# A change to a kernel

A Trainium2 kernel in raw Bass. Each change is traced through the code before it is run; then its result is given, and at the end why.

## The inputs

From the reference program:

~~~python
kernel_name = 'mk_decoder_postln_d1_seqx_r8_0944d7'
~~~

The reference program's inputs, by name, type and shape:

~~~text
x: float32 [4, 256, 256]
ctx_1024: float32 [4, 256, 128]
L0_attn_wq: float32 [256, 256]
L0_attn_bq: float32 [256]
L0_attn_wk: float32 [256, 256]
L0_attn_bk: float32 [256]
L0_attn_wv: float32 [256, 256]
L0_attn_bv: float32 [256]
L0_attn_wg: float32 [256, 256]
L0_attn_bg: float32 [256]
L0_attn_wo: float32 [256, 256]
L0_attn_bo: float32 [256]
L0_attn_gn_w: float32 [256]
L0_attn_gn_b: float32 [256]
L0_attn_gamma: float32 [16]
L0_xattn_in_proj_w: float32 [256, 128]
L0_xattn_conv_w: float32 [256, 4]
L0_xattn_conv_b: float32 [256]
L0_xattn_x_proj_w: float32 [40, 256]
L0_xattn_dt_proj_w: float32 [256, 8]
L0_xattn_dt_proj_b: float32 [256]
L0_xattn_A_log: float32 [256, 16]
L0_xattn_D: float32 [256]
L0_ffn_Wg: float32 [8, 256]
L0_ffn_W1: float32 [896, 256]
L0_ffn_W2: float32 [256, 896]
L0_ffn_W3: float32 [896, 256]
L0_ffn_A1: float32 [8, 32, 256]
L0_ffn_B1: float32 [8, 896, 32]
L0_ffn_A2: float32 [8, 32, 896]
L0_ffn_B2: float32 [8, 256, 32]
L0_ffn_A3: float32 [8, 32, 256]
L0_ffn_B3: float32 [8, 896, 32]
~~~

## The kernel

This version passes the check below. Parts that the changes do not touch are left out, as marked.

~~~python
import concourse.bass as bass
from concourse import mybir
from contextlib import ExitStack
B, S, H = 4, 256, 256
P = 128
NT, NH2 = S // P, H // P
HEADS, DH = 16, 16
GH = P // DH
DI, DS, DR, DC = 256, 16, 8, 4
E, R, F = 8, 32, 896
FM = F // P
EPS = 1e-5
# ... lines 13 to 21 left out
for _n, _w in (("bq", 2), ("bk", 2), ("bg", 2), ("gnw", 2), ("gnb", 2), ("cw", 2 * DC), ("cb", 2),
# ... lines 23 to 37 left out
PER = dict(
# ... lines 39 to 43 left out
    kv_ready=1, sc_ready=8, av_done=4, gn_step=12, gn_pow=1, ro_lin=2, ro_ready=1, xb_ready=1,
# ... lines 45 to 47 left out
    xl_ready=1, am_ready=4, amh_ready=4, aml_ready=4,
# ... lines 49 to 58 left out
GEN_END = [("sc_ready", i + 1) for i in range(8)] + [("gn_step", 6), ("gn_step", 9), ("r1_ready", 1), ("zT_ready", 1)]
# ... lines 60 to 96 left out
def decoder_layer(nc, x, xT, ctxT, vec, rows, gamma, wattn, wssm, wdt, wroute, wff, wsp, out):
# ... lines 98 to 102 left out
    with ExitStack() as ctx:
# ... lines 104 to 127 left out
        def v_(name):
            a, b_ = VEC[name]
            return vec_sb[:, a:b_]
# ... lines 131 to 183 left out
        gavg = sb("gavg", P, 2, 2)
        gsq = sb("gsq", P, 2)
        gvar = sb("gvar", P, 2)
        grs = sb("grs", P, 2)
        gscale = sb("gscale", P, 2)
        gms = sb("gms", P, 2)
        gshift = sb("gshift", P, 2)
# ... lines 191 to 260 left out
        sem = {n: ctx.enter_context(nc.semaphore(n)) for n in PER}
# ... lines 262 to 280 left out
        def need(eng, name, b, n):
            value = (GEN_BASE[b] if name == "gen_filled" else b * PER[name]) + n
            if value > 0:
                eng.wait_ge(sem[name], value + (name in GIVEN))
# ... lines 285 to 416 left out
            spread(B - 1)
            store(B - 1)
            need(sp, "y_out", B, 0)
        @block.gpsimd
        def _(pool):
            pc = sem["pool_const"]
            pool.memset(ident[:], 0.0).then_inc(pc, 1)
            pool.memset(xpad[:], 0.0).then_inc(pc, 1)
            pool.wait_ge(pc, 1)
            pool.affine_select(out=ident[:], in_=ident[:], compare_op=ALU.not_equal, fill=1.0, base=0,
                               pattern=[[-1, P]], channel_multiplier=1).then_inc(pc, 1)
            pool.memset(headblk[:], 1.0).then_inc(pc, 1)
            pool.memset(mhalf[:], -0.5).then_inc(pc, 1)
            pool.memset(decay[:], 0.0).then_inc(pc, 1)
            pool.wait_ge(pc, 4)
            blk = headblk[:].rearrange("p (g r) -> p g r", r=DH)
            pool.affine_select(out=blk, in_=blk, compare_op=ALU.is_ge, fill=0.0, base=0,
                               pattern=[[-DH, GH], [0, DH]], channel_multiplier=1).then_inc(pc, 1)
            pool.memset(spread_raw, 0.0).then_inc(pc, 1)
            pool.wait_ge(pc, 8)
            pool.affine_select(out=blk, in_=blk, compare_op=ALU.is_ge, fill=0.0, base=DH - 1,
                               pattern=[[DH, GH], [0, DH]], channel_multiplier=-1).then_inc(pc, 1)
            pool.memset(vpad[:], 0.0).then_inc(pc, 1)
            pool.memset(geps[:], 0.0).then_inc(pc, 1)
            for e_ in range(E):
                pool.memset(slots8[:, e_:e_ + 1], float(E - e_)).then_inc(pc, 1)
            for i in range(6):
                view = spread_raw[:, min(i, 4) * P:(min(i, 4) + 1) * P].rearrange("q (e r) -> q e r", r=R)
                step, base = (-1, -(E * (i // 2) + 4 * (i % 2))) if i < 4 else (0, -(2 * E + i - 4))
                if i == 5:
                    pool.wait_ge(pc, 16 + E)
                pool.affine_select(out=view, in_=view, compare_op=ALU.not_equal, fill=1.0, base=base,
                                   pattern=[[step, 4], [0, R]], channel_multiplier=1).then_inc(pc, 1)
            pool.wait_ge(pc, 17 + E)
            pool.tensor_scalar_mul(headavg[:], headblk[:], 1.0 / DH).then_inc(pc, 1)
            def drive_unit(b, i):
                j, c = i % 2, i // 2
                if i == 0:
                    need(pool, "du_ready", b, 1)
                if j == 0:
                    need(pool, f"b_in{c % 2}", b - 1, 16 * (c // 2 + 1))
                if i >= RING:
                    need(pool, "y_part", b, i - RING + 2)
                pool.tensor_tensor(ring[:, i % RING], du[:, j].unsqueeze(1).broadcast_to([P, UN, S]),
                                   brow[:, c % 2], ALU.mult).then_inc(sem["drive_ready"], 1)
            def times_c(b, i):
                j, c = i % 2, i // 2
                need(pool, f"c_in{c % 2}", b - 1, 16 * (c // 2 + 1))
                need(pool, "state_ready", b, i + 1)
                need(pool, "out_ready", b, i)
                unit = ring[:, i % RING]
                pool.tensor_tensor(unit, unit, crow[:, c % 2], ALU.mult).then_inc(sem["out_ready"], 1)
            def split_high(c):
                if c == 0:
                    pool.wait_ge(sem["w_raw0"], 16)
                pool.tensor_copy(wflat[:, 0, 0, c * BLOCK:(c + 1) * BLOCK], raw_block(0, c)).then_inc(sem["pool_high"], 1)
            def split_low(w, c):
                cs = slice(c * BLOCK, (c + 1) * BLOCK)
                name, at = HIGH_SEM[w]
                pool.wait_ge(sem[name], at + c + 1)
                pool.tensor_tensor(wflat[:, 1, w, cs], raw_block(w, c), wflat[:, 0, w, cs], ALU.subtract
                                   ).then_inc(sem["w_low"], 1)
            def decayed_queries(b):
                need(pool, "q_ready", b, 2)
                if b == 0:
                    pool.wait_ge(sem["mask_ready"], MASKS)
                pool.tensor_tensor(qd[:], q_sb[:, :, P:], qdec[:], ALU.mult).then_inc(sem["qd_ready"], 1)
            def bias(b):
                need(pool, "xn_in", b, 16)
                if b == 0:
                    pool.wait_ge(sem["w_rows"], 16)
                pool.tensor_tensor(xb[:], xn_sb[:], bo_row.unsqueeze(1).broadcast_to([P, NT, H]), ALU.add
                                   ).then_inc(sem["xb_ready"], 1)
            def root(b, src, dst, ready, n, done):
                need(pool, ready, b, n)
                pool.tensor_tensor(dst[:], src[:], mhalf[:], ALU.pow).then_inc(sem[done], 1)
            def first_times_c(b, i):
                j, c = i % 2, i // 2
                if c in (0, 2):
                    pool.wait_ge(sem[f"c_first{c // 2}"], 16)
# ... lines 497 to 502 stand in the diff
                pool.tensor_tensor(ro[:], rlin[:], gate[:], ALU.mult).then_inc(sem["ro_ready"], 1)
            def first(b, nb):
                need(pool, "u_ready", b, 1)
                bias(b)
                split_high(0)
                split_high(1)
                need(pool, "dt_step", b, 4)
                split_high(2)
                split_high(3)
                decayed_queries(b)
                split_low(0, 0)
                split_low(0, 1)
                for i in range(UNITS):
# ... lines 516 to 521 stand in the diff
                        root(b, ve, rs, "r1_ready", 7, "r1_pow")
                    if i in LOW_POOL:
                        split_low(*LOW_POOL[i])
                root(b, ve, rs, "r2_ready", 9, "r2_pow")
            def stage(b, fb, nb):
# ... lines 527 to 534 stand in the diff
                    drive_unit(b, 1)
                    decayed_queries(b)
                need(pool, "am_ready", fb, 4)
                pool.tensor_tensor(mkT[:, 1], mkT[:, 0], mkT[:, 1], ALU.add).then_inc(sem["mk1_ready"], 1)
                for n, (m, k) in enumerate(MAIN):
# ... lines 540 to 545 stand in the diff
                            root(b, ve, rs, "r1_ready", 7, "r1_pow")
                        for i in SCANS[n]:
                            if i + 2 < UNITS:
                                drive_unit(b, i + 2)
                            if i in ON_POOL:
# ... lines 551 to 556 stand in the diff
                        need(pool, "q3_ready", fb, n + 1)
                        need(pool, "xs_used", fb, max(n - 3, 0))
                        need(pool, "xsum_ready", fb, MAIN[n - 4][0] + 1 if n >= 4 else 0)
                        pool.tensor_tensor(xs[:, n % 4], fq[:, m % 2], ratioT[:], ALU.mult).then_inc(sem["xs_ready"], 1)
                        early = MAIN.index((m, 0))
                        need(pool, "xs_ready", fb, m + 1)
                        if b is not None and m == 0:
                            need(pool, "gate_ready", b, 1)
                        if b is not None and m == 2:
                            need(pool, "av_done", b, 4)
                        pool.tensor_tensor(xsums[m], xs[:, early % 4], xs[:, n % 4], ALU.add
                                           ).then_inc(sem["xsum_ready"], 1)
                    if b is not None and n == 13:
                        root(b, ve, rs, "r2_ready", 9, "r2_pow")
                if b is None:
                    root(fb, ve3, rs3, "r3_ready", 8, "r3_pow")
            pool.wait_ge(pc, CONSTS)
            batches(pool, first, stage)
        @block.scalar
        def _(act):
            act.dma_start(ctx_sb[:], ctxT[0]).then_inc(sem["ctx_in"], 16)
            act.dma_start(gamma_b[:], gamma.partition_broadcast(P)).then_inc(sem["w_gamma"], 16)
            act.dma_start(wattn_sb[:, 0], wattn[:, 0:2 * H].rearrange("p (k n) -> p k n", k=2)).then_inc(sem["w_q"], 16)
            act.wait_ge(sem["w_vec"], 16)
            act.activation(nega[:], v_("alog").rearrange("p (j n) -> p j n", j=2), ACT.Exp).then_inc(sem["act_const"], 1)
            act.wait_ge(sem["dve_const"], 3)
            act.wait_ge(sem["pool_const"], PADDED)
            def decays(b, i):
                j, c = i % 2, i // 2
                if i == 0:
                    need(act, "dt_step", b, 4)
                to = decay_of(b, i)
                if b == 0 or i not in BANKED:
                    need(act, "state_ready", b, {9: 4, 12: 5, 14: 10}.get(i, max(i - 1, 0)) if b > 0 else max(i - 1, 0))
                elif i == BANKED[0]:
                    need(act, "sc_ready", b, 8)
                else:
                    need(act, "out_ready", b, max(k for k in BANKED if k < i) + 1)
                if b > 0 and i in BANKED:
                    act.activation(to[:, :, 0:1], mhalf[:].unsqueeze(2), ACT.Copy, scale=0.0)
                for n in range(UN):
                    s_ = c * UN + n
                    act.activation(to[:, n, 1:], delta[:, j, 1:], ACT.Exp, scale=nega[:, j, s_:s_ + 1]
                                   ).then_inc(sem["decay_ready"], 1)
            def bank(b, name):
                i = g_sc(b) + G_Z if name == "Z" else order(b).index(name)
                need(act, "gen_filled", b, i + 1)
                return v3(gen[gen_at(b, i)][:], S)
            def conv_input(b):
                g = bank(b, "IN")
                need(act, "drive_ready", b, 0)
                for j in range(2):
                    if j == 1:
                        act.activation(xpad[:, :, DC - 1:], g, ACT.Copy).then_inc(sem["conv_in"], 1)
                    act.activation(cv[:, j], g[:, j], ACT.Identity, bias=cbh[:, j:j + 1],
                                   scale=cwh[:, j, DC - 1:DC]).then_inc(sem["conv_in"], 1)
            def conv_tanh(b):
                need(act, "conv_step", b, 6)
                act.activation(cth, cv[:], ACT.Tanh).then_inc(sem["conv_tanh"], 1)
            def queries(b):
                g = bank(b, "Q")
                need(act, "qd_ready", b, 0)
                for t in range(2):
                    act.activation(q_sb[:, t], g[:, t], ACT.Identity, bias=v_("bq")[:, t:t + 1]).then_inc(sem["q_ready"], 1)
            def keys(b):
                if b == 0:
                    act.wait_ge(sem["head_filled"], H_K)
                    g = xf[1]
                else:
                    g = bank(b, "K")
                for t in range(2):
                    act.activation(kT[:, t], g[:, t], ACT.Identity, bias=v_("bk")[:, t:t + 1]).then_inc(sem["k_ready"], 1)
            def low_rank(b):
                g = bank(b, "DBL")
                need(act, "bc_out", b, 0)
                act.activation(dbl[:], g[0:DR + 2 * DS, 0], ACT.Copy).then_inc(sem["dbl_ready"], 1)
            def positive(b, g):
                for j in range(2):
                    act.activation(dt_pos[:, j], g[:, j], ACT.Relu, bias=v_("dtb")[:, j:j + 1]).then_inc(sem["dt_parts"], 1)
            def softplus(b):
                softplus_exp(b)
                softplus_log(b)
            def softplus_exp(b):
                g = bank(b, "DT")
                for j in range(2):
                    act.activation(dt_abs[:, j], g[:, j], ACT.Abs, bias=v_("dtb")[:, j:j + 1]).then_inc(sem["dt_parts"], 1)
                need(act, "dt_parts", b, 2)
                act.activation(dt_e, dt_abs[:], ACT.Exp, scale=-1.0).then_inc(sem["dt_exp"], 1)
            def softplus_log(b):
                need(act, "dt_exp", b, 1)
                act.activation(dt_ln[:], dt_e, ACT.Ln, bias=1.0).then_inc(sem["dt_log"], 1)
            def gate_linear(b):
# ... lines 649 to 654 left out
                for t in range(2):
                    act.activation(glin[:, t], g[:, t], ACT.Identity, bias=bgh[:, t:t + 1], scale=0.5
# ... lines 657 to 663 left out
            def start_y(b):
                for j in range(2):
                    act.activation(yT[:, j], u[:, j], ACT.Copy, scale=v_("D")[:, j:j + 1]).then_inc(sem["y_init"], 1)
# ... lines 667 to 669 left out
            def normed(b, src, dst, ready, done):
                need(act, ready, b, 1)
                for t in range(NT):
                    act.activation(dst[:, t], src[:, t], ACT.Identity, bias=nm[:, t:t + 1], scale=rs[:, t:t + 1]
                                   ).then_inc(sem[done], 1)
            def am_high(fb, which):
                for i in which:
                    need(act, "am_ready", fb, i + 1)
# ... lines 678 to 712 left out
            def spare(s):
# ... lines 714 to 717 left out
                if kind == "K":
# ... lines 719 to 721 left out
                    for t in range(2):
                        act.activation(spare_k[:, t], g[:, t], ACT.Identity, bias=v_("bk")[:, t:t + 1]
                                       ).then_inc(sem["spare_k_ready"], 1)
                else:
                    if turn:
                        act.wait_ge(sem["g_out"], 16)
                    for t in range(2):
                        act.activation(spare_g[:, t], g[:, t], ACT.Identity, bias=bgh[:, t:t + 1], scale=0.5
                                       ).then_inc(sem["spare_g_ready"], 1)
            def norm_lin(b):
                need(act, "gn_step", b, 12)
                for t in range(2):
                    act.activation(rlin[:, t], ret[:, t], ACT.Identity, bias=gshift[:, t:t + 1],
                                   scale=gscale[:, t:t + 1]).then_inc(sem["ro_lin"], 1)
# ... lines 736 to 852 left out
            def stage(b, fb, nb):
                later(b, fb)
                for n in range(len(MAIN)):
# ... lines 856 to 869 left out
                    if n == 10 and b is not None and fb > 0:
                        need(act, "r3_shift", fb - 1, 1)
                        for t in range(NT):
                            act.activation(yo[:, t], r3[:, t], ACT.Identity, bias=nm3[:, t:t + 1], scale=rs3[:, t:t + 1]
# ... lines 874 to 883 left out
        def _(pe):
# ... lines 885 to 1069 left out
            def shrink(fb, n):
# ... lines 1071 to 1075 left out
                if n == 0:
                    need(pe, "am_ready", fb, 4)
# ... lines 1078 to 1140 left out
            def group_mean(b):
                gen_free(b, g_sc(b) + G_MEAN)
                need(pe, "gn_step", b, 5)
                mm(gen[gen_at(b, g_sc(b) + G_MEAN)][:, 0:4], headavg[:], gmv[:].rearrange("p t s -> p (t s)"), start=True, stop=True
                   ).then_inc(sem["gen_filled"], 1)
            def group_var(b):
                gen_free(b, g_sc(b) + G_VAR)
                need(pe, "gn_step", b, 8)
# ... lines 1149 to 1358 left out
        def _(dve):
            dc = sem["dve_const"]
            dve.wait_ge(sem["w_vec"], 16)
            dve.tensor_scalar(bgh[:], v_("bg"), 0.5, None, ALU.mult).then_inc(dc, 1)
            dve.tensor_scalar(cwh[:].rearrange("p j k -> p (j k)"), v_("cw"), 0.5, None, ALU.mult).then_inc(dc, 1)
            dve.tensor_scalar(cbh[:], v_("cb"), 0.5, None, ALU.mult).then_inc(dc, 1)
# ... lines 1365 to 1432 left out
            def positive(b):
# ... lines 1434 to 1436 left out
                for j in range(2):
                    dve.tensor_scalar(dt_pos[:, j], g[:, j], v_("dtb")[:, j:j + 1], 0.0, ALU.add, ALU.max
                                      ).then_inc(sem["dt_parts"], 1)
            def step_small(b):
# ... lines 1441 to 1443 left out
                dve.tensor_tensor(dt_w[:], dt_e, dt_w[:], ALU.subtract).then_inc(sem["dt_step"], 1)
# ... lines 1445 to 1479 left out
                if i - 1 in ON_POOL:
                    need(dve, "out_ready", b, i)
                unit = ring[:, i % RING]
                dve.tensor_tensor(unit, decay_of(b, i) if i in BANKED else unit, crow[:, c % 2], ALU.mult
                                  ).then_inc(sem["out_ready"], 1)
            def decayed(b, i):
                need(dve, "gen_filled", b, g_sc(b) + i + 1)
                need(dve, "av_done", b, i // 2)
                dve.tensor_tensor(sc[:, i % 2].rearrange("p (c a) i -> p c a i", c=2),
                                  gen[gen_at(b, g_sc(b) + i)][:].rearrange("p (c a i) -> p c a i", c=2, a=2),
                                  dmask[:, 2 * i:2 * i + 2].unsqueeze(1).broadcast_to([P, 2, 2, P]),
                                  ALU.mult).then_inc(sem["sc_ready"], 1)
            def masked_inputs(fb, which):
                for i in which:
                    slot = AM_ORDER[i]
                    need(dve, "mk_ready", fb, max(slot % 2, i) + 1 if i < 2 else slot % 2 + 1)
                    if i == 0 and fb == 0:
                        need(dve, "gate_lin", 1, 2)
                    if i >= 2:
                        need(dve, "aml_ready", fb, i - 1)
                    dve.tensor_tensor(am_of(fb, slot)[:], a2p[slot // 2][:], mkT[:, slot % 2], ALU.mult
                                      ).then_inc(sem["am_ready"], 1)
            def low_inputs(fb, which):
                for i in which:
                    need(dve, "amh_ready", fb, i + 1)
                    slot = AM_ORDER[i]
                    dve.tensor_tensor(am[:, 1, slot], am_of(fb, slot)[:], am[:, 0, slot], ALU.subtract
                                      ).then_inc(sem["aml_ready"], 1)
            def norm_stats(b, src, st_, mv_, ve_, ready, n):
                need(dve, ready, b, n)
                for t in range(NT):
                    dve.bn_stats(st_[:, t], src[:, t]).then_inc(sem[ready], 1)
                need(dve, ready, b, n + 2)
                dve.memset(ve_[:], EPS).then_inc(sem[ready], 1)
                for t in range(NT):
                    dve.bn_aggr(mv_[:, t], st_[:, t]).then_inc(sem[ready], 1)
                need(dve, ready, b, n + 5)
                dve.tensor_tensor(ve_[:], mv_[:, :, 1], ve_[:], ALU.add).then_inc(sem[ready], 1)
            def norm_shift(b, mv_, rs_, nm_, pow_, done):
                need(dve, pow_, b, 1)
                dve.scalar_tensor_tensor(nm_[:], mv_[:, :, 0], -1.0, rs_[:], ALU.mult, ALU.mult).then_inc(sem[done], 1)
            def norm_apply(b, src, mv_, rs_, dst, pow_, done):
                need(dve, pow_, b, 1)
                for t in range(NT):
                    dve.tensor_scalar(dst[:, t], src[:, t], mv_[:, t, 0:1], rs_[:, t:t + 1], ALU.subtract, ALU.mult
                                      ).then_inc(sem[done], 1)
            def first_scan(b, i):
                flat = lambda ap: ap.rearrange("p n t -> p (n t)")
                need(dve, "decay_ready", b, UN * (i + 1))
                need(dve, "drive_ready", b, i + 1)
                if i >= RING:
                    need(dve, "y_part", b, i - RING + 2)
                dve.tensor_tensor_scan(flat(ring[:, i % RING]), flat(decay[:, i % 2]), flat(drives[i % 3][:]), 0.0,
                                       ALU.mult, ALU.add).then_inc(sem["state_ready"], 1)
            def first(b, nb):
                conv(b)
                masks(10, HEADS)
                dve.wait_ge(sem["mask_ready"], HEADS)
                dve.wait_ge(sem["w_rows"], 16)
                dve.wait_ge(sem["pool_const"], CONSTS)
                token_values(b)
                query_decays()
                token_keys(b)
                positive(b)
                step_small(b)
                step_sum(b)
                need(dve, "dt_step", b, 4)
                dve.tensor_tensor(du[:], delta[:], u[:], ALU.mult).then_inc(sem["du_ready"], 1)
                chunk_state(b)
                decayed(b, 0)
                decayed(b, 1)
                for i in range(UNITS):
                    first_scan(b, i)
                    if 1 <= i <= 3:
                        decayed(b, 2 * i)
                        decayed(b, 2 * i + 1)
                    if i == 4:
                        group_stats(b)
                        gate_silu(b)
                    if i == 5:
# ... lines 1560 to 1567 stand in the diff
                        attended(b, first_r1)
                    if i == 13:
                        norm_shift(b, mv, rs, nm, "r1_pow", "r1_shift")
                    if i in SPARE_DVE:
                        spare_values(SPARE_DVE[i])
                z_gate(b)
                need(dve, "decay_ready", b, 2 * DS)
                crossed(b)
                norm_stats(b, r2, st, mv, ve, "r2_ready", 3)
                norm_shift(b, mv, rs, nm, "r2_pow", "r2_shift")
                seam(b, nb)
            def seam(b, nb):
                if nb is not None:
                    conv(nb)
                need(dve, "x2T_ready", b, 2)
                dve.tensor_tensor(x2s[:, 1], xf[XF_BANK[X_X2]][:], x2s[:, 0], ALU.subtract).then_inc(sem["xl_ready"], 1)
                route(b, 0)
                route(b, 1)
            def end_sum(fb):
                need(dve, "down_done", fb, 2)
                need(dve, "keep_ready", fb, 1)
                for t in range(NT):
                    dve.scalar_tensor_tensor(r3[:, t], ret[:, t], share[:, t:t + 1], keep[:, t], ALU.mult, ALU.add
                                             ).then_inc(sem["r3_ready"], 1)
            def later(b, fb):
                if fb > 0:
                    end_sum(fb - 1)
                if b == 1:
                    for c in range(1, PER_W):
                        split_low(2, c)
                    gate_silu(b)
                if b is not None:
                    step_small(b)
                if fb > 0 and b is None:
                    norm_stats(fb - 1, r3, st3, mv3, ve3, "r3_ready", 2)
                if fb > 0 and b is None:
                    norm_apply(fb - 1, r3, mv3, rs3, yo, "r3_pow", "y_ready")
                need(dve, "a_filled", fb, 2)
                dve.wait_ge(sem["w_low"], BLOCKS - PER_W + 1)
                masked_inputs(fb, (0, 1))
                if b == 1:
                    step_sum(b)
                    token_values(b)
                if b is not None:
                    token_keys(b)
                if b is not None and fb > 0:
                    step_add(b)
                low_inputs(fb, (0, 1))
                if b is not None:
                    chunk_state(b)
                if b is not None and fb > 0:
                    step_last(b)
                masked_inputs(fb, (2, 3))
                if b is not None:
                    gated_block(fb, 0)
                low_inputs(fb, (2, 3))
                if b is not None:
                    decayed(b, 0)
                    decayed(b, 1)
                    gated_block(fb, 1)
            def last_norm(fb):
                need(dve, "r3_pow", fb, 1)
                dve.scalar_tensor_tensor(nm3[:], mv3[:, :, 0], -1.0, rs3[:], ALU.mult, ALU.mult
                                         ).then_inc(sem["r3_shift"], 1)
            def group_stats(b):
                need(dve, "av_done", b, 4)
                for t in range(2):
                    dve.bn_stats(gst[:, t], ret[:, t]).then_inc(sem["gn_step"], 1)
                need(dve, "gn_step", b, 2)
                dve.memset(geps[:, :, 1], EPS).then_inc(sem["gn_step"], 1)
                for t in range(2):
                    dve.bn_aggr(gmv[:, t], gst[:, t]).then_inc(sem["gn_step"], 1)
            def group_mean(b):
                need(dve, "gen_filled", b, g_sc(b) + G_MEAN + 1)
                dve.tensor_tensor(gavg[:], gen[gen_at(b, g_sc(b) + G_MEAN)][:, 0:4].rearrange("p (t s) -> p t s", t=2), geps[:],
                                  ALU.add).then_inc(sem["gn_step"], 1)
                need(dve, "gn_step", b, 6)
                dve.tensor_tensor(gdev[:], gmv[:, :, 0], gavg[:, :, 0], ALU.subtract).then_inc(sem["gn_step"], 1)
                need(dve, "gn_step", b, 7)
                dve.tensor_tensor(gsq[:], gdev[:], gdev[:], ALU.mult).then_inc(sem["gn_step"], 1)
# ... lines 1648 to 1660 stand in the diff
                dve.tensor_tensor(r1[:], g, xb[:], ALU.add).then_inc(sem["r1_ready"], 1)
                norm_stats(b, r1, st, mv, ve, "r1_ready", 1)
            def z_gate(b):
                need(dve, "z_tanh", b, 1)
                dve.scalar_tensor_tensor(zs[:], zth[:], 1.0, x1[:], ALU.add, ALU.mult).then_inc(sem["r2_ready"], 1)
            def crossed(b):
                need(dve, "y_part", b, UNITS + 1)
                need(dve, "zT_ready", b, 1)
                dve.tensor_tensor(r2[:], acc[:], zT[:], ALU.mult).then_inc(sem["r2_ready"], 1)
                need(dve, "r2_ready", b, 2)
                dve.tensor_tensor(r2[:], r2[:], x1[:], ALU.add).then_inc(sem["r2_ready"], 1)
            def split_high(w, c):
                if c == 0:
                    dve.wait_ge(sem[f"w_raw{w}"], 16)
                dve.tensor_copy(wflat[:, 0, w, c * BLOCK:(c + 1) * BLOCK], raw_block(w, c)
                                ).then_inc(sem[HIGH_SEM[w][0]], 1)
            def split_low(w, c):
                cs = slice(c * BLOCK, (c + 1) * BLOCK)
                name, at = HIGH_SEM[w]
                dve.wait_ge(sem[name], at + c + 1)
                dve.tensor_tensor(wflat[:, 1, w, cs], raw_block(w, c), wflat[:, 0, w, cs], ALU.subtract
                                  ).then_inc(sem["dve_low"], 1)
            def gated_block(fb, n):
                o = xf[xf_bank(fb, X_MAIN + n)]
                need(dve, "th_ready", fb, n + 1)
                dve.scalar_tensor_tensor(fs[:, n % 2], fth[:, n % 2], 1.0, o[:, 0], ALU.add, ALU.mult
                                         ).then_inc(sem["s_ready"], 1)
                need(dve, "s_ready", fb, n + 1)
                m, k = MAIN[n]
                if k == 0:
                    need(dve, "xs_used", fb, max(n - 3, 0))
                    need(dve, "xsum_ready", fb, MAIN[n - 4][0] + 1 if n >= 4 else 0)
                    product = xs[:, n % 4]
                else:
                    need(dve, "xs_ready", fb, max(m - 1, 0))
                    product = fq[:, m % 2]
                dve.tensor_tensor(product, fs[:, n % 2], o[:, 1], ALU.mult).then_inc(sem["q3_ready"], 1)
            def stage(b, fb, nb):
                later(b, fb)
                for n in range(len(MAIN)):
                    units = SCANS[n] if b is not None else []
                    if b is not None and n in (3, 4):
                        decayed(b, 2 * n - 2)
                        decayed(b, 2 * n - 1)
                    if b is not None and n == 2:
                        gated_block(fb, n)
                        if b > 1:
                            gate_silu(b)
                    if units:
                        scan(b, units[0])
                    last = n == 11
                    if units and not last:
                        times_c(b, units[0])
                    if b is not None and n == 1:
                        decayed(b, 2)
                        decayed(b, 3)
                    if b is not None and n == 7 and fb > 0:
                        norm_stats(fb - 1, r3, st3, mv3, ve3, "r3_ready", 2)
                    if b is not None and n == 9 and fb > 0:
                        last_norm(fb - 1)
                    if b is None or n > 2:
                        gated_block(fb, n)
                    if units and last:
                        norm_shift(b, mv, rs, nm, "r1_pow", "r1_shift")
                    if b is not None and n == 12:
                        times_c(b, UNITS - 1)
                    for i in units[1:]:
                        scan(b, i)
                        times_c(b, i)
                    if b is not None:
                        if n == 4:
                            group_stats(b)
                        if n == 5:
# ... lines 1734 to 1741 stand in the diff
                        if n == 12:
                            z_gate(b)
                        if n == 13:
                            crossed(b)
                            second_input(fb, 0)
                            norm_stats(b, r2, st, mv, ve, "r2_ready", 3)
                    elif n == 13:
                        second_input(fb, 0)
                if b is not None:
                    norm_shift(b, mv, rs, nm, "r2_pow", "r2_shift")
                second_input(fb, 1)
                need(dve, "a2_ready", fb, 2)
                dve.tensor_tensor(a2m[:, 0], a2m[:, 0], a2m[:, 1], ALU.add).then_inc(sem["a2_ready"], 1)
                route(fb, 2)
                if b is not None:
                    seam(b, nb)
                else:
                    end_sum(fb)
                    norm_stats(fb, r3, st3, mv3, ve3, "r3_ready", 2)
                    norm_apply(fb, r3, mv3, rs3, yo, "r3_pow", "y_ready")
            def second_input(fb, k):
                need(dve, "xs_used", fb, len(MAIN) - 1 + k)
                need(dve, "mk1_ready", fb, 1)
                dve.tensor_tensor(a2m[:, k], a2p[k][:], mkT[:, k], ALU.mult).then_inc(sem["a2_ready"], 1)
            def route(b, part_):
                step = [(0, 4, 16)[part_]]
                def did(ins):
                    step[0] += 1
                    ins.then_inc(sem["rt_step"], 1)
                    need(dve, "rt_step", b, step[0])
                wide = lambda ap: ap.unsqueeze(2).broadcast_to([P, NT, E])
                slots = slots8[:].unsqueeze(1).broadcast_to([P, NT, E])
                if part_ == 0:
                    need(dve, "xf_filled", b, X_LG + 1)
                    logits = xf[XF_BANK[X_LG]][:, 0, 0:NT * E].rearrange("p (t e) -> p t e", t=NT)
                    did(dve.tensor_reduce(t1[:], logits, AX.X, ALU.max))
                    dve.tensor_tensor(lg[:], logits, wide(t1[:]), ALU.subtract).then_inc(sem["lg_ready"], 1)
                    need(dve, "lg_ready", b, 1)
                    did(dve.scalar_tensor_tensor(eq[:], lg[:], 0.0, slots, ALU.is_equal, ALU.mult))
                    did(dve.tensor_reduce(t1[:], eq[:], AX.X, ALU.max))
                    did(dve.tensor_tensor(mk0, eq[:], wide(t1[:]), ALU.is_equal))
                if part_ == 1:
                    need(dve, "lg_exp", b, 1)
                    did(dve.tensor_reduce(top[:, :, 0], le[:], AX.X, ALU.max))
                    did(dve.scalar_tensor_tensor(pr[:], mk0, -4.0, le[:], ALU.mult, ALU.add))
                    did(dve.tensor_reduce(top[:, :, 1], pr[:], AX.X, ALU.max))
                    did(dve.tensor_tensor(eq[:], pr[:], wide(top[:, :, 1]), ALU.is_equal))
                    did(dve.tensor_tensor(eq[:], eq[:], slots, ALU.mult))
                    did(dve.tensor_reduce(t1[:], eq[:], AX.X, ALU.max))
                    did(dve.tensor_tensor(mk1[:], eq[:], wide(t1[:]), ALU.is_equal))
                    did(dve.tensor_tensor(md, mk1[:], mk0, ALU.subtract))
                    did(dve.reciprocal(t2[:], top[:, :, 0]))
                    did(dve.tensor_tensor(ratio[:], top[:, :, 1], t2[:], ALU.mult))
                    did(dve.tensor_copy(ratio_high.bitcast(f32r), ratio[:]))
                    did(dve.tensor_tensor(ratio_low, ratio[:], ratio_high, ALU.subtract))
                if part_ == 2:
                    did(dve.tensor_tensor(t1[:], top[:, :, 0], top[:, :, 1], ALU.add))
                    did(dve.reciprocal(t2[:], t1[:]))
                    did(dve.scalar_tensor_tensor(share[:], top[:, :, 0], 0.5, t2[:], ALU.mult, ALU.mult))
            batches(dve, first, stage)
def kernel(**inputs):
    import numpy as np
    import concourse.bacc as bacc
    from concourse import mybir
    from concourse.bass_utils import run_bass_kernel_spmd
    a = {k: np.asarray(v) for k, v in inputs.items()}
    g = lambda n: a["L0_" + n]
    def cols(m):
        m = m.reshape(m.shape[0], -1)
        return m.reshape(-1, P, m.shape[1]).transpose(1, 0, 2).reshape(P, -1)
    flatT = lambda m: m.reshape(-1, m.shape[-1]).T
    vecs = np.concatenate([cols(g(n)) for n in ("attn_bq", "attn_bk", "attn_bg", "attn_gn_w", "attn_gn_b", "xattn_conv_w",
                                                "xattn_conv_b", "xattn_dt_proj_b", "xattn_D", "xattn_A_log")], axis=1)
    rows = np.stack([g("attn_bv"), g("attn_bo")])
    wattn = np.concatenate([cols(g(n)) for n in ("attn_wq", "attn_wk", "attn_wv", "attn_wg", "attn_wo")], axis=1)
    wssm = np.concatenate([flatT(g("xattn_in_proj_w")), cols(flatT(g("xattn_x_proj_w")))], axis=1)
    lora = lambda m: m.transpose(0, 2, 1).reshape(E * R, -1)
    wff = np.concatenate([cols(m) for m in (
        flatT(g("ffn_A1")), flatT(g("ffn_A3")), flatT(g("ffn_A2")), flatT(g("ffn_W2")), lora(g("ffn_B2")))], axis=1)
    x = a["x"]
# ... lines 1822 to 1836 left out
~~~

## The check

Each version is built for the chip and then run in the instruction-level simulator with its race detector on. The run must end, and the outputs must be finite and agree with the reference within bounds. A version can fail by a data race, a semaphore race, a deadlock, NaN or inf, wrong values, a read of memory that it has not written, or a refusal by the build. The simulator fills memory that was never written with NaN and refuses most reads of bytes that still belong to an earlier tile.

## Change 1, to the kernel above

~~~diff
--- before.py
+++ after.py
@@ -497,6 +497,13 @@
                 need(pool, "state_ready", b, i + 1)
                 unit = ring[:, i % RING]
                 pool.tensor_tensor(unit, unit, first_c[:, c * UN:(c + 1) * UN], ALU.mult).then_inc(sem["out_ready"], 1)
+            def group_scale(b):
+                need(pool, "gn_pow", b, 1)
+                pool.tensor_tensor(gscale[:], grs[:], v_("gnw"), ALU.mult).then_inc(sem["gn_step"], 1)
+                need(pool, "gn_step", b, 10)
+                pool.tensor_tensor(gms[:], gscale[:], gavg[:, :, 0], ALU.mult).then_inc(sem["gn_step"], 1)
+                need(pool, "gn_step", b, 11)
+                pool.tensor_tensor(gshift[:], v_("gnb"), gms[:], ALU.subtract).then_inc(sem["gn_step"], 1)
             def gated(b):
                 need(pool, "ro_lin", b, 2)
                 need(pool, "gate_ready", b, 1)
@@ -516,6 +523,7 @@
                     first_times_c(b, i)
                     if i == 6:
                         root(b, gvar, grs, "gn_step", 9, "gn_pow")
+                        group_scale(b)
                     if i == 9:
                         gated(b)
                     if i == 12:
@@ -527,8 +535,6 @@
                 if fb > 0 and b is None:
                     root(fb - 1, ve3, rs3, "r3_ready", 8, "r3_pow")
                 if b is not None:
-                    need(pool, "am_ready", fb, 1)
-                    bias(b)
                     need(pool, "dt_step", b, 4)
                     pool.tensor_tensor(du[:], delta[:], u[:], ALU.mult).then_inc(sem["du_ready"], 1)
                     drive_unit(b, 0)
@@ -540,6 +546,7 @@
                     if b is not None:
                         if n == 7:
                             root(b, gvar, grs, "gn_step", 9, "gn_pow")
+                        group_scale(b)
                         if n == 8:
                             gated(b)
                         if n == 11:
@@ -551,6 +558,8 @@
                                 times_c(b, i)
                         if n == 8 and fb > 0:
                             root(fb - 1, ve3, rs3, "r3_ready", 8, "r3_pow")
+                        if n == 3:
+                            bias(b)
                     if k == 1:
                         if m == 0:
                             need(pool, "rw_ready", fb, 1)
@@ -1560,8 +1569,6 @@
                         group_mean(b)
                     if i == 7:
                         group_var(b)
-                    if i == 8:
-                        group_scale(b)
                     if i in HIGH_DVE:
                         split_high(*HIGH_DVE[i])
                     if i == 12:
@@ -1648,13 +1655,6 @@
             def group_var(b):
                 need(dve, "gen_filled", b, g_sc(b) + G_VAR + 1)
                 dve.tensor_tensor(gvar[:], gen[gen_at(b, g_sc(b) + G_VAR)][:, 0:2], gavg[:, :, 1], ALU.add).then_inc(sem["gn_step"], 1)
-            def group_scale(b):
-                need(dve, "gn_pow", b, 1)
-                dve.tensor_tensor(gscale[:], grs[:], v_("gnw"), ALU.mult).then_inc(sem["gn_step"], 1)
-                need(dve, "gn_step", b, 10)
-                dve.tensor_tensor(gms[:], gscale[:], gavg[:, :, 0], ALU.mult).then_inc(sem["gn_step"], 1)
-                need(dve, "gn_step", b, 11)
-                dve.tensor_tensor(gshift[:], v_("gnb"), gms[:], ALU.subtract).then_inc(sem["gn_step"], 1)
             def attended(b, r1):
                 g = bank(b, G_OUT, H)
                 need(dve, "xb_ready", b, 1)
@@ -1734,8 +1734,6 @@
                             group_mean(b)
                         if n == 6:
                             group_var(b)
-                        if n == 7:
-                            group_scale(b)
                         if n == 10:
                             need(dve, "decay_ready", b, 2 * DS)
                             attended(b, r1)
~~~

### Trace

**Step 1. The diff, hunk by hunk.**
- Hunk 1 (pool): defines `group_scale(b)` on GpSimd. It reads `grs`, `gavg`, `v_("gnw")`, `v_("gnb")`, writes `gscale`, `gms`, `gshift` (each [P, 2]), waits on `gn_pow` and `gn_step`, and increments `gn_step` three times.
- Hunk 2 (pool `first`): adds `group_scale(b)` below the `root(... "gn_pow")` call of `if i == 6:`.
- Hunk 3 (pool `stage`): removes `need(pool, "am_ready", fb, 1)` and `bias(b)` ahead of the `du` product.
- Hunk 4 (pool `stage` loop): adds `group_scale(b)` after the `n == 7` root.
- Hunk 5 (pool `stage` loop): adds `if n == 3: bias(b)`. This touches `xb`, `xn_sb`, `xb_ready` and `xn_in`.
- Hunks 6, 7, 8 (DVE): remove the call at `i == 8`, the function, and the call at `n == 7`.

**Step 2. Operands of the new function.** `gavg[:, :, 0]` is a strided view of [P, 2, 2], giving [P, 2]. No operand is in PSUM, which GpSimd cannot access. Multiply and subtract through `pool.tensor_tensor` already appear in `times_c` and `split_low`. `gms` is consumed only by the third instruction among the printed lines. Legality gives no fault.

**Step 3. Batch 0, in `first`.** Are the inputs ready on Pool? `root(b, gvar, grs, "gn_step", 9, "gn_pow")` waits `gn_step >= 9`. The DVE counts are 2 for `bn_stats`, 1 for the memset, 2 for `bn_aggr` (total 5), 3 in `group_mean` (total 8), and 1 in `group_var` (total 9). So `gavg`, written at count 6, is complete. Then `need(pool, "gn_pow", b, 1)` waits for 1, and the root that gives it was issued immediately before. The root writes `grs` and this wait is on its increment, so it is the proper one for `grs`. The `gn_step` waits for 10 and 11 order the next two reads, and the third product brings the count to 12, equal to `gn_step=12` in `PER`.

The reader is `norm_lin`, with `need(act, "gn_step", b, 12)`; it finds `gshift` and `gscale` written. In `first` the added call is at 24 spaces, the same column as the root call inside `if i == 6:`, so it runs once.

Could this Pool wait block something that DVE needs before its `i == 7`? The root with its wait for 9 already stood at this place on Pool, and the added waits are on values that Pool alone produces right after. No new outside dependency is added in `first`.

**Step 4. `v_("gnw")` and `v_("gnb")` on Pool.** Who orders the DMA into `vec_sb`? DVE begins with `dve.wait_ge(sem["w_vec"], 16)`, and Pool waits for DVE's `gn_step` 9 in the root. Pool's reads therefore follow the load by that chain.

**Step 5. Cross-batch use of `gn_step`.** Could batch 1's DVE increments mix with Pool's 10 to 12 of batch 0? Batch 1's `group_stats` is in DVE's `stage`. Before it, in `first`, DVE runs `attended(b, first_r1)` at `i == 12`, whose output block depends on the gated attention result, which follows `ro_lin`; `ro_lin` follows `gn_step` 12. The PE lines between `ro` and that output are left out, but the data path runs through `gated`, which waits for `ro_lin` 2. No mix shows up in the printed lines.

**Step 6. The call in `stage`: which block holds it?** The context reads:

`if b is not None:` at 20 spaces
`if n == 7:` at 24 spaces
`root(b, gvar, grs, "gn_step", 9, "gn_pow")` at 28 spaces
`group_scale(b)` at 24 spaces
`if n == 8:` at 24 spaces

The added line stands in the column of `if n == 7:`, not in that of the root. It is thus a statement of the `b is not None` block and runs on every trip of `for n, (m, k) in enumerate(MAIN):`, n = 0 included. In hunk 2 the same 24 spaces was the inner column; here the nest is one level deeper.

**Step 7. Run the first trip of the first stage with a batch, b = 1, fb = 0.** After `first`, `gn_pow` has been incremented once, so it holds 1. Pool passes the `du` and drive work, `decayed_queries(b)`, then the `mkT` sum, and enters n = 0. The `n == 7` test is false, so no root is issued. `group_scale(1)` begins with `need(pool, "gn_pow", b, 1)`: value = 1 * `PER["gn_pow"]` + 1 = 2. If `gn_pow` were in `GIVEN`, batch 0 would have the same offset, and one further increment would still be missing.

Who can raise it from 1 to 2? Among the printed lines the only increment of `gn_pow` is `root(..., "gn_pow")` on Pool. For batch 1 that call is at n == 7, later in this same Pool program. The wait stands ahead of it in Pool's own stream, and Pool executes its stream in order. The increment can never be issued.

**Step 8. Can another engine free it?** `PER` gives `gn_pow=1` per batch, and the root of batch 1 is that one increment; another increment in unseen lines would break the count of the passing code. The other engines stop in turn: DVE's scans need `drive_ready` for units that Pool issues with `drive_unit(b, i + 2)` after this point, and `gated_block` needs `xs_ready`, also from Pool. Nothing depends on timing, so every schedule stops.

**Step 9. What later trips would do.** Had n = 0 been passable, fourteen calls at n = 0 to 13 would add 42 to `gn_step` where three fit the budget of 12 per batch. That only matters beyond the stop.

**Step 10. The moved `bias`.** It runs at n = 3, before DVE's `attended` at n == 10, which waits `xb_ready` 1. The removed `am_ready` 1 wait went with the old place; Pool still waits `am_ready` 4 ahead of the loop, which is stronger. `xn_in` 16 is still awaited inside `bias`. The previous reader of `xb` is DVE's `attended` of the batch before, and batch b's `dt_step` 4 and batch fb's `am_ready` 4 come from DVE after it. The move keeps its order, though it is never reached.

**Step 11. Removed DVE blocks.** DVE loses its `gn_pow` wait and the waits for 10 and 11. Its next `gn_step` wait is the next batch's `need(dve, "gn_step", b, 2)`, which asks for 12b + 2, covered as in step 5.

**Step 12. Weighing.** Batch 0 goes through `first`. In the first stage of batch 1, Pool waits at n = 0 for `gn_pow` 2, which only its own root at n == 7 can give. This is certain and comes before any other candidate. The forecast is a deadlock, found by the simulator stopping.

Verdict before the run: it deadlocks (chance of passing: 2 in 100).

### Result

The version deadlocked.

~~~text
DeadlockException: Deadlock detected!
simulate(): machine quiescent with 25 timeline(s) still parked — deadlock:
  core 0 I-127: parked on SemWait { wait: SyncWait { sync_type: semaphore, id: 122, ant_name: Some("out_ready"), wait_mode: sem_ge_imm, wait_value: Some(18), wait_reg: None }, receive_overhead_ns: 0 }
  core 0 I-1356: parked on SemWait { wait: SyncWait { sync_type: semaphore, id: 121, ant_name: Some("state_ready"), wait_mode: sem_ge_imm, wait_value: Some(19), wait_reg: None }, receive_overhead_ns: 8 }
  core 0 I-2505: parked on SemWait { wait: SyncWait { sync_type: semaphore, id: 122, ant_name: Some("out_ready"), wait_mode: sem_ge_imm, wait_value: Some(17), wait_reg: None }, receive_overhead_ns: 29 }
  core 0 I-400: parked on SemWait { wait: SyncWait { sync_type: semaphore, id: 139, ant_name: Some("gn_pow"), wait_mode: sem_ge_imm, wait_value: Some(2), wait_reg: None }, receive_overhead_ns: 35 }
[cut]
~~~

## Trying a fix

Steps 6 to 8 found it. I-400, parked on gn_pow >= 2, is group_scale(1) at n = 0: 1 * 1 + 1 = 2, ahead of the n == 7 root. The out_ready and state_ready waits are followers; the list is cut. The call must join that root's branch.

~~~diff
--- before.py
+++ after.py
@@ -547,5 +547,5 @@
                         if n == 7:
                             root(b, gvar, grs, "gn_step", 9, "gn_pow")
-                        group_scale(b)
+                            group_scale(b)
                         if n == 8:
                             gated(b)
~~~

The root now gives gn_pow before group_scale waits for it, and three increments per batch close gn_step at 12. Overwriting gscale follows ro_lin of the batch before. The remaining risk is the bias moved to n == 3: a left-out wait for xb_ready, such as one on the load queue, could now block something Pool needs earlier. No printed line shows such a cycle, so a pass is likely. Chance of passing: 84 in 100.

The patched version passed the check.

The pass confirms that the nested call ends the deadlock, with batch order intact in the simulator; the patch was not run on a chip. It cures the fault and gives up nothing of the change. The `bias` move passed with the rest but was not tested alone. "The call must join that root's branch" is too strong: its own `if n == 8:` ahead of `gated(b)` also follows the root on Pool. That place was not run, and what it would hold back on the Scalar engine rests on left-out lines. Calling the other waits followers guessed at left-out lines.

## Why change 1 failed

The rule comes from the code: a queue cannot pass a wait whose only increment it issues later. The Trainium skill's hang guide lists unsatisfiable semaphore waits as a cause of hangs. Before the change, the wait for `gn_pow` stood on DVE under its own `if n == 7:`, while Pool issued the root, so the wait did not stand ahead of its own increment on one queue. A chip would hang too (not run).

The trace in hindsight. The forecast was right, and by the real cause; steps 6 and 7 decided it, and they hold. Recounted: `gn_step` reaches 9 before the root and 12 after the three instructions of `group_scale`, and fourteen calls would add 42. Step 3 calls the third one a product; it is a subtraction, which does not change the count. The printed wait value also settles the `GIVEN` doubt: no offset was added. The ordering across batches in step 5 rested partly on left-out PE lines; the patched version supports it in the simulator only.

To carry over. When a block moves to another engine's loop, read which `if` its indentation puts it under, and run the first trip: each wait must have its increment issued earlier on that queue or by an engine that can still proceed.
